# A change to a kernel

A Trainium2 kernel in raw Bass for eight cores. Each change is traced through the code before it is run; then its result is given, and at the end why.

## The inputs

From the reference program:

~~~python
kernel_name = 'mk_adaln_d1_jaxref_r4_1a2336'
~~~

The reference program's inputs, by name, type and shape, before any split over the cores:

~~~text
L0_attn_x: float32 [32, 512, 256]
L0_attn_Wq: float32 [256, 256]
L0_attn_bq: float32 [256]
L0_attn_Wk: float32 [256, 256]
L0_attn_bk: float32 [256]
L0_attn_Wv: float32 [256, 256]
L0_attn_bv: float32 [256]
L0_attn_Wq2: float32 [256, 256]
L0_attn_bq2: float32 [256]
L0_attn_Wk2: float32 [256, 256]
L0_attn_bk2: float32 [256]
L0_attn_Wv2: float32 [256, 256]
L0_attn_bv2: float32 [256]
L0_attn_Wo: float32 [256, 256]
L0_attn_bo: float32 [256]
L0_attn_gamma: float32 [256]
L0_attn_beta: float32 [256]
L0_ffn_w_gate: float32 [704, 256]
L0_ffn_w_up: float32 [704, 256]
L0_ffn_w_down: float32 [256, 704]
L0_c: float32 [32, 256]
L0_wmod: float32 [256, 1536]
~~~

## The kernel

This version passes the check below. Parts that the changes do not touch are left out, as marked.

~~~python
from contextlib import ExitStack
import concourse.bass as bass
from concourse import mybir
F32 = mybir.dt.float32
F32R = mybir.dt.float32r
ALU = mybir.AluOpType
ACT = mybir.ActivationFunctionType
AX = mybir.AxisListType
P = 128
EPS_BLOCK_LN = 1e-5
EPS_ATTN_LN = 1e-3
EPS_QK = 1e-6
# ... lines 13 to 18 left out
MIN_MAX = FP4_MAX * MIN_SCALE
ROUND_K = 2.0 ** 22 - 2.0
# ... lines 21 to 28 stand in the diff
        y_stats:0:0 y_stats:0:1 project_qk:1:0 x1_stats:0:0 project_qk:1:1 modulate:0:0 project_qk:1:2 project_qk:1:3
        modulate:0:1 x_fit:0:0 shift:1:0 shift:1:1 x1_stats:0:1 shift:1:2 x_fill:0:0 shift:1:3 x_fit:0:1 modulate:0:2
        modulate:0:3 x_fit:0:2 x_fill:0:1 stats:2:0 h_fit:0:0.- h_fill:0:0.- x_fill:0:2 y_stats:1:0 y_stats:1:1
# ... lines 32 to 39 left out
        modulate:3:1 y_stats:3:1 h_fit:2:2.- x_fit:3:1 h_fill:2:2.- x1_stats:3:1 x_fill:3:1 h_fit:2:3.- modulate:3:2
        modulate:3:3 h_fill:2:3.- residual:2:0 residual:2:1 x_fit:3:3 h_fit:3:0.- x_fill:3:3 h_fill:3:0.- h_fit:3:1.-
        residual:2:2 h_fill:3:1.- residual:2:3 h_fit:3:2.- residual:3:0 h_fill:3:2.- h_fit:3:3.0 h_fit:3:3.1
# ... lines 43 to 72 stand in the diff
        split_qk_row_low w_max:0:3 w_grid:0:1 set_gates w_scale:0:3 project_qk:0:0 w_invert:0:3 project_qk:0:1
        w_step:0:2 project_qk:0:2 sum_heads:0:1 set_rows project_qk:0:3 set_v split_rows set_bv states:0:0 sum_heads:0:3
        guard_qk:0:0 invert_qk:0:0 fold_v:0:0 fold_v_low:0:0 w_step:0:3 w_grid:0:2 attend:0:0 attend:0:1 stats:1:0
# ... lines 76 to 108 left out
        h_step:3:1.- gate_up:3:2.0 h_grid:3:1.- residual:2:3 gate_up:3:2.1 h_max:3:2.- h_scale:3:2.- h_invert:3:2.-
        turn_tail:3.1:3.3 residual:3:0 h_step:3:2.- h_grid:3:2.- gate_up:3:3.0 h_max:3:3.0 h_scale:3:3.0 h_invert:3:3.0
        gate_up:3:3.1 h_max:3:3.1 h_scale:3:3.1 h_step:3:3.0 h_invert:3:3.1 h_grid:3:3.0 residual:3:1 h_step:3:3.1
# ... lines 112 to 138 stand in the diff
    NB, L, D = x.shape
    T = L // P
    KC = D // P
    GC = gate_up_raw.shape[1] // D
    I = GC * P // 2
# ... lines 144 to 150 left out
    DTAIL = I - (DC - 1) * P
# ... lines 152 to 160 stand in the diff
        def sem(name):
# ... lines 162 to 165 left out
        sel = sb("sel", [P, NB, P], F32R)
        head_mask = sb("head_mask", [P, P])
# ... lines 168 to 174 stand in the diff
        wvT = sb("wvT", [P, KC, D])
# ... lines 176 to 178 left out
        x_in = sb("x_in", [P, T, D])
# ... lines 180 to 214 left out
        gate_s = tmp("gate_s", [NB, 2, D])
# ... lines 216 to 231 stand in the diff
        xq_m = sb("xq_m", [P, 2, XB])
# ... lines 233 to 251 left out
        hq_a = sb("hq_a", [P, I])
# ... lines 253 to 259 stand in the diff
        dn_x, dn_v, dn_a = (tmp(n, [P, NDN]) for n in ("dn_x", "dn_v", "dn_a"))
        set_up.close()
# ... lines 262 to 270 stand in the diff
        qk_bank = bank[2:4]
        qk_banks = [bank[n] for n in (2, 3, 0, 1)]
        g_bank, u_bank, q_bank, d_bank = bank[4], bank[5], bank[6], bank[7]
        LOADS = ["c", "mod_first", "qk", "vec_cols", "vec_rows", "mod_rest", "v", "wo", "gate_up_0", "gate_up_1",
                 "gate_up_2", "down"]
        loaded = {n: sem("loaded_" + n) for n in LOADS}
# ... lines 277 to 290 stand in the diff
            hq_a_ready hq_t_ready hq_g_ready hq_ready hqT_mm hqT_ready tail_h_ready dn_mm f_o_ready out_ready
            stored_0 stored_1""".split()
        S = {n: sem(n) for n in names}
        block = ctx.enter_context(nc.Block())
        def reached(eng, name, b, per, k, back=0):
            value = b * per + (k + 1 - back)
            if value > 0:
                eng.wait_ge(S[name], value)
# ... lines 299 to 324 left out
        def spread(ap):
            return ap.unsqueeze(2).broadcast_to([ap.shape[0], ap.shape[1], FP4_BLOCK])
# ... lines 327 to 344 left out
        def run(engine, steps):
            def number(word):
                if "." in word:
                    return tuple(number(part) for part in word.split("."))
                return None if word == "-" else int(word)
            for entry in ORDER[engine].split():
                name, *which = entry.split(":")
# ... lines 352 to 358 stand in the diff
            def fetch(name, dst, src):
                names = "bcd"[:len(dst.shape) - 1]
                flat = dst.rearrange(f"p {' '.join(names)} -> p ({' '.join(names)})") if len(names) > 1 else dst
                sp.dma_start(flat, src).then_inc(loaded[name], 16)
# ... lines 363 to 369 left out
            sp.dma_start(x_in[:], x_v[0]).then_inc(S["x_loaded"], 16)
# ... lines 371 to 378 left out
            def load(b):
                reached(sp, "norm1_ready", b, T, T - 1, T)
                reached(sp, "xb_ready", b, T, T - 1, T)
                sp.dma_start(x_in[:], x_v[b]).then_inc(S["x_loaded"], 16)
# ... lines 383 to 388 stand in the diff
                elif t % 2 == 1:
                    tiles = slice(t - 1, t + 1)
                else:
# ... lines 392 to 398 stand in the diff
        def _(pool):
# ... lines 400 to 404 left out
            def normaliser(b, n, ve, nm, rstd, nmr, groups, k):
# ... lines 406 to 412 left out
                pool.tensor_tensor(nmr[:, cols], nm[:, cols], rstd[:, cols], ALU.mult).then_inc(S[f"nmr{n}_ready"], 1)
# ... lines 414 to 437 left out
            def set_rows(*_):
                pool.wait_ge(loaded["vec_rows"], 16)
                pool.wait_ge(U["ga_ready"], 1)
                for n, w in enumerate((gamma, beta)):
                    pool.tensor_tensor(rows_f[:, R_G + n * D:R_G + (n + 1) * D], gates[:, 0], w,
                                       ALU.mult).then_inc(U["g_rows_ready"], 1)
            def w_fit(_, piece):
                v, w = (piece_of(a, d, piece) for a, d in ((gu_v, dn_v), (gu_x, dn_x)))
                pool.wait_ge(U["w_r_ready"], piece + 1)
                pool.tensor_tensor(blocks(v), blocks(w), spread(w_r[:, piece_blocks(piece)]),
                                   ALU.mult).then_inc(U["w_v_ready"], 1)
            def w_fill(_, piece):
                q, g = (piece_of(a, d, piece) for a, d in ((gu_a, dn_a), (gu_v, dn_v)))
                pool.wait_ge(U["w_g_ready"], piece + 1)
                pool.tensor_tensor(blocks(q), blocks(g), spread(w_s[:, piece_blocks(piece)]),
                                   ALU.mult).then_inc(U["w_q_ready"], 1)
            def y_stats(b, pair):
                cols = slice(2 * pair, 2 * pair + 2)
                reached(pool, "ve2_ready", b, 2, pair)
                reached(pool, "x1_ready", b, T, 2 * pair + 1, T)
                pool.tensor_tensor(rstd2[:, cols], ve2[:, cols], half_neg[:, cols],
                                   ALU.pow).then_inc(S["rstd2_ready"], 1)
# ... lines 460 to 483 stand in the diff
                reached(pool, "xq_t_ready", b, T, t, 2)
                reached(pool, "xq_a_ready", b, T, t, 2)
                pool.tensor_tensor(tile_blocks(xq_v[:, s]), tile_blocks(h2[:, x_tiles(b, t)]), tile_spread(xq_r[:, s]),
                                   ALU.mult).then_inc(S["xq_v_ready"], x_count(b))
            def x_fill(b, t):
# ... lines 489 to 491 left out
                pool.tensor_tensor(tile_blocks(xq[:, s]), tile_blocks(xq_g[:, s]), tile_spread(xq_ds[:, s]),
                                   ALU.mult).then_inc(S["xq_ready"], x_count(b))
            def h_fit(b, k):
# ... lines 495 to 498 left out
                pool.tensor_tensor(blocks(hq_v[:, t % 2, c]), blocks(hh[:, t % 2, c]), spread(hq_r[:, t % 2, g]),
                                   ALU.mult).then_inc(S["hq_v_ready"], 1)
# ... lines 501 to 506 left out
            def residual(b, t):
# ... lines 508 to 517 left out
        def _(act):
# ... lines 519 to 527 left out
            def stats_join(b, _):
                moments(b, 1, mv1, ve1, nm1, eps_ln[:, 0:1], 1, 0)
            def y_join(b, pair):
# ... lines 531 to 535 left out
            def x1_join(b, pair):
# ... lines 537 to 540 left out
            def set_qk(*_):
                for k in range(KC):
                    act.wait_ge(U["wqk_mm"], k + 1)
                    act.activation(wqk[0][:, k], bank[5 + k][:], ACT.Copy).then_inc(U["wqk_hi_ready"], 1)
            def set_rows(*_):
                act.wait_ge(U["mod_row_mm"], 1)
                act.activation(gate_s[:, 0], bank[4][0:NB, 0:D], ACT.Copy).then_inc(U["gate_in_ready"], 1)
                act.activation(gates[:, 0], bank[4][0:NB, 0:D], ACT.Abs, scale=2.0).then_inc(U["gate_in_ready"], 1)
                act.activation(rows_f[:, R_LN + D:R_LN + 2 * D], bank[4][0:NB, D:2 * D],
                               ACT.Copy).then_inc(U["sb_row_ready"], 1)
                act.wait_ge(U["mod_row_mm"], 2)
                act.activation(gate_s[:, 1], bank[5][0:NB, D:2 * D], ACT.Copy).then_inc(U["gate_in_ready"], 1)
                act.activation(gates[:, 1], bank[5][0:NB, D:2 * D], ACT.Abs, scale=2.0).then_inc(U["gate_in_ready"], 1)
            def set_v(*_):
                act.wait_ge(U["wvT_mm"], 1)
                act.activation(wvT[:], bank[7][:].rearrange("p (c k) -> p c k", c=KC),
# ... lines 557 to 567 stand in the diff
                act.activation(a, v, ACT.Abs, scale=ROUND_K).then_inc(U["w_a_ready"], 1)
            def w_turn(_, unit):
# ... lines 570 to 581 stand in the diff
                act.activation(xn[:, t], x_in[:, t], ACT.Identity, bias=nmr1[:, t:t + 1],
                               scale=rstd1[:, t:t + 1]).then_inc(S["norm1_ready"], 1)
            def turn_h(b, _):
# ... lines 585 to 591 left out
            def project_qk(b, t):
# ... lines 593 to 595 left out
            def spread_r(b, _):
                reached(act, "qks_r_ready", b, 1, 0)
                reached(act, "hT_mm", b, 1, 0)
                act.activation(r_sp[:].rearrange("p t (h e) -> p (t h) e", e=HEAD),
                               spread(qks_r[:].rearrange("p t h -> p (t h)")),
                               ACT.Copy).then_inc(S["r_sp_ready"], 1)
            def turn_r(b, _):
                reached(act, "o_ready", b, KC, KC - 1, KC)
                for n in range(KC):
                    reached(act, "rT_mm", b, KC, n)
                    act.activation(rT[:, n], tr_bank[n][:], ACT.Copy).then_inc(S["rT_ready"], 1)
            def fold_v(b, _):
                reached(act, "wvs_mm", b, 1, 0)
                reached(act, "o_mm", b, KC, KC - 1, KC)
                act.activation(wvs[0][:], qk_bank[1][:].rearrange("p (k e) -> p k e", k=KC),
                               ACT.Copy).then_inc(S["wvs_hi_ready"], 1)
            def modulate(b, t):
                reached(act, "nmr3_ready", b, 2, t // 2)
# ... lines 614 to 640 stand in the diff
                reached(act, "xq_g_ready", b, T, t, 2)
                act.activation(xq_a[:, s], xq_v[:, s], ACT.Abs, scale=ROUND_K).then_inc(S["xq_a_ready"], x_count(b))
            def turn_tail(hidden, x):
# ... lines 644 to 647 left out
                if hidden:
                    b, t = hidden
                    reached(act, "dn_mm", b, 2 * T, 2 * t, 4)
                    act.activation(tailH[:, t % 2], turned_[:, 0:KC], ACT.Copy).then_inc(S["tail_h_ready"], 1)
                if x:
                    b, t = x
                    reached(act, "up_mm", b, 2 * T, 2 * t + 1, 4)
                    act.activation(tailT[0][:, t % 2], turned_[:, KC:], ACT.Copy).then_inc(S["tail_hi_ready"], 1)
# ... lines 656 to 661 left out
            def h_size(b, k):
# ... lines 663 to 666 left out
            def turn_hidden(b, t):
                reached(act, "hqT_mm", b, T, t)
                reached(act, "dn_mm", b, 2 * T, 2 * t + 1, 4)
                act.activation(hqT[:, t % 2], q_bank[:].rearrange("p (k r) -> p k r", r=P),
# ... lines 671 to 678 stand in the diff
        @block.vector
        def _(dve):
# ... lines 681 to 688 left out
            def stats(b, _):
                dve.wait_ge(S["x_loaded"], (b + 1) * 16)
                reached(dve, "mv1_ready", b, T, T - 1, T)
                for t in range(T):
                    dve.bn_stats(stat1[:, t], x_in[:, t]).then_inc(S["bn1_ready"], 1)
            def stats_means(b, _):
                means(b, 1, stat1, mv1, 1, 0)
            def set_c(*_):
                dve.wait_ge(U["c_th_ready"], 1)
                dve.scalar_tensor_tensor(c_u[:], c_th[:], 1.0, c_in[:], ALU.add, ALU.mult).then_inc(U["c_u_ready"], 1)
# ... lines 699 to 730 left out
            def set_rows(*_):
# ... lines 732 to 735 left out
                dve.tensor_tensor(rows_f[:, R_YB:R_YB + D], bank[6][0:NB, 0:D], b_o, ALU.add).then_inc(U["yb_row_ready"], 1)
            def set_gates(*_):
                dve.wait_ge(U["gate_in_ready"], 4)
                dve.tensor_scalar(gate_s[:], gate_s[:], 0.0, -0.5, ALU.is_ge, ALU.add).then_inc(U["gate_sign_ready"], 1)
                dve.wait_ge(U["gate_sign_ready"], 1)
                dve.scalar_tensor_tensor(rows_f[:, R_LN + 2 * D:], gates[:, 1], 0.5, gate_s[:, 1], ALU.max,
                                         ALU.mult).then_inc(U["gb_row_ready"], 1)
                dve.scalar_tensor_tensor(gates[:, 0], gates[:, 0], 0.5, gate_s[:, 0], ALU.max,
                                         ALU.mult).then_inc(U["ga_ready"], 1)
            def set_v(*_):
                for j in range(KC):
                    dve.wait_ge(U["t_v_mm"], 1)
                    dve.tensor_scalar(t_v[:, j], bank[4][:, j * NB:(j + 1) * NB], bv[:, j:j + 1], None,
                                      ALU.add).then_inc(U["t_v_ready"], 1)
            def set_bv(*_):
                for e in range(KC):
                    dve.wait_ge(U["bvT_mm"], 1)
                    dve.tensor_scalar(bvT[:, e], bank[4][:, (KC + e) * NB:(KC + e + 1) * NB], bv2[:, e:e + 1], None,
# ... lines 754 to 760 stand in the diff
                dve.wait_ge(loaded["down" if piece == DOWN else f"gate_up_{piece}"], 16)
                dve.tensor_reduce(out=w_m[:, groups_], in_=blocks(piece_of(gu_x, dn_x, piece)), axis=AX.X, op=ALU.max,
                                  apply_absolute_value=True).then_inc(U["w_m_ready"], 1)
            def w_scale(_, piece):
                groups_ = piece_blocks(piece)
                dve.wait_ge(U["w_m_ready"], piece + 1)
                dve.tensor_scalar(w_d[:, groups_], w_m[:, groups_], *SCALE_DOWN, ALU.mult, ALU.min).then_inc(U["w_d_ready"], 1)
                dve.tensor_scalar(w_s[:, groups_], w_m[:, groups_], *SCALE, ALU.mult, ALU.min).then_inc(U["w_s_ready"], 1)
# ... lines 769 to 772 left out
            def w_step(_, piece):
                t, a, v = (piece_of(g, d, piece) for g, d in ((gu_x, dn_x), (gu_a, dn_a), (gu_v, dn_v)))
                dve.wait_ge(U["w_a_ready"], piece + 1)
                dve.scalar_tensor_tensor(t, a, ROUND_MIN, v, ALU.max, ALU.subtract).then_inc(U["w_t_ready"], 1)
# ... lines 777 to 781 left out
            def w_turn(_, unit):
# ... lines 783 to 785 left out
            def turn_h(b, _):
# ... lines 787 to 796 left out
            def project_qk(b, t):
# ... lines 798 to 810 left out
            def states(b, _):
# ... lines 812 to 817 left out
            def fold_v(b, _):
                reached(dve, "bvs_mm", b, 1, 0)
                dve.tensor_copy(bvs[:], qk_bank[0][:, KC * P:KC * P + KC]).then_inc(S["bvs_ready"], 1)
            def fold_v_low(b, _):
                reached(dve, "wvs_hi_ready", b, 1, 0)
                dve.tensor_tensor(wvs[1][:], qk_bank[1][:].rearrange("p (k e) -> p k e", k=KC),
                                  wvs[0][:].bitcast(F32), ALU.subtract).then_inc(S["wvs_lo_ready"], 1)
            def attend(b, n):
# ... lines 826 to 829 left out
                dve.scalar_tensor_tensor(oT_f[:, n], tr_bank[n][:], bvs[:, n:n + 1], rT[:, n], ALU.add,
                                         ALU.mult).then_inc(S["o_ready"], 1)
# ... lines 832 to 837 left out
                    dve.bn_stats(stat2[:, t], y[t % 2]).then_inc(S["bn2_ready"], 1)
# ... lines 839 to 850 stand in the diff
                reached(dve, "norm3_ready", b, T, tiles[1], T)
                reached(dve, "kept", b, 1, 0, 1)
                for t in tiles:
                    reached(dve, "u_ready", b, T, t)
                    reached(dve, "xb_ready", b, T, t)
                    dve.scalar_tensor_tensor(x1[:, t], y_u[:, t], rstd2[:, t:t + 1], xb[:, t], ALU.mult,
                                             ALU.add).then_inc(S["x1_ready"], 1)
            def x1_stats(b, pair):
                tiles = (2 * pair, 2 * pair + 1)
                reached(dve, "mv3_ready", b, T, tiles[1], T)
                for t in tiles:
                    reached(dve, "x1_ready", b, T, t)
                    dve.bn_stats(stat3[:, t], x1[:, t]).then_inc(S["bn3_ready"], 1)
# ... lines 864 to 914 left out
            def h_scale(b, k):
# ... lines 916 to 919 left out
                dve.tensor_scalar(hq_ds[:, t % 2, g], hq_m[:, g], MIN_MAX, SCALE_DOWN[0], ALU.max,
                                  ALU.mult).then_inc(S["hq_ds_ready"], 1)
# ... lines 922 to 926 left out
            def h_step(b, k):
# ... lines 928 to 930 left out
                dve.scalar_tensor_tensor(hq_t[:, c], hq_a[:, c], ROUND_MIN, hq_v[:, t % 2, c], ALU.max,
                                         ALU.subtract).then_inc(S["hq_t_ready"], 1)
            def h_grid(b, k):
                t, c = k[0], h_cols(k)
                h_reached(dve, "hq_t_ready", b, k)
                dve.scalar_tensor_tensor(hq_g[:, c], hq_a[:, c], ROUND_MIN, hq_t[:, c], ALU.max,
                                         ALU.subtract).then_inc(S["hq_g_ready"], 1)
            def residual(b, t):
# ... lines 939 to 945 stand in the diff
                w_turn=w_turn, stats=stats, turn_h=turn_h, project_qk=project_qk,
                sum_heads=sum_heads, invert_qk=invert_qk, states=states, fold_v=fold_v, fold_v_low=fold_v_low,
                attend=attend, y_gain=y_gain, y_add=y_add, y_stats=y_stats, x1_stats=x1_stats,
# ... lines 949 to 954 left out
        def _(pe):
# ... lines 956 to 1002 left out
            def set_v(*_):
# ... lines 1004 to 1015 left out
            def set_bv(*_):
# ... lines 1017 to 1021 left out
            def w_turn(_, unit):
                pe.wait_ge(U["w_q_ready"], min(unit, DOWN) + 1)
                if unit == 0:
                    pe.wait_ge(U["cb_row_ready"], 1)
                    pe.wait_ge(U["gate_in_ready"], 4)
                    pe.wait_ge(U["bvT_ready"], KC)
                elif unit == 1:
                    pe.wait_ge(U["yb_row_ready"], 1)
                    pe.wait_ge(U["wvT_ready"], 1)
# ... lines 1031 to 1035 left out
                for n, (dst, _) in enumerate(turned(unit)):
# ... lines 1037 to 1041 left out
                    else:
                        j = 2 * (unit - DOWN) + n
                        for k in range(KC):
                            first = k * I + min(j * P, I - P)
# ... lines 1046 to 1059 stand in the diff
                        pe.wait_ge(U["consts_ready"], 1)
                    for k in range(KC):
                        last = pe.transpose(tr_bank[k][:, t * P:(t + 1) * P], xn[:, t, k * P:(k + 1) * P], ident[:])
                last.then_inc(S["hT_mm"], 1)
            def project_qk(b, t):
# ... lines 1065 to 1080 left out
            def states(b, _):
# ... lines 1082 to 1085 left out
                last.then_inc(S["s_mm"], 1)
# ... lines 1087 to 1093 stand in the diff
                    last.then_inc(S["rT_mm"], 1)
            def fold_v(b, _):
                reached(pe, "s_ready", b, 1, 0)
                if b == 0:
                    pe.wait_ge(U["wvT_ready"], 1)
                    pe.wait_ge(U["bvT_ready"], KC)
# ... lines 1100 to 1108 left out
            def attend(b, n):
# ... lines 1110 to 1115 left out
                group(tr_bank[n][:], pairs).then_inc(S["o_mm"], 1)
            def project_o(b, t):
# ... lines 1118 to 1128 left out
                        pe.matmul(y[:, k * P:(k + 1) * P], part[:, k, tile], identr[:], start=False, stop=False,
                                  skip_group_check=True)
# ... lines 1131 to 1140 stand in the diff
                b, per, k, *back = event
# ... lines 1142 to 1176 left out
            def turn_hidden(b, t):
# ... lines 1178 to 1187 left out
            def down(b, th_):
# ... lines 1189 to 1194 left out
                for j in range(DH) if h == 0 else range(DH, DC):
                    a = hqT[:, t % 2, j] if h == 0 else tailH[:, t % 2, j - DH]
                    last = pe.matmul(d_bank[:, 0:D], a, wdn[:, j], start=j == DH, stop=j == DH - 1)
# ... lines 1198 to 1205 stand in the diff
    import numpy as np
# ... lines 1207 to 1240 left out
~~~

## The check

Each version is built for the chip and then run in the instruction-level simulator with its race detector on. The run must end, and the outputs must be finite and agree with the reference within bounds. A version can fail by a data race, a semaphore race, a deadlock, NaN or inf, wrong values, a read of memory that it has not written, or a refusal by the build. The simulator fills memory that was never written with NaN and refuses most reads of bytes that still belong to an earlier tile.

## Change 1, to the kernel above

~~~diff
--- before.py
+++ after.py
@@ -21,8 +21,8 @@
 ROUND_MIN = 2.0 ** 22 + 2.0
 ORDER = {
     "sync": """
-        shift:0:3 shift:1:3 shift:2:3 residual:0:3 residual:0:1 residual:1:3 residual:1:1 residual:2:3 residual:2:1
-        residual:3:2 residual:3:1 residual:3:3""",
+        store_rows spread:0:0 spread:1:0 spread_gb shift:0:3 shift:1:3 spread:2:0 shift:2:3 spread:3:0 residual:0:3
+        residual:0:1 residual:1:3 residual:1:1 residual:2:3 residual:2:1 residual:3:2 residual:3:1 residual:3:3""",
     "gpsimd": """
         w_fit:0:0 stats:0:0 w_fit:0:1 w_fill:0:0 w_fit:0:2 set_rows project_qk:0:0 project_qk:0:1 w_fit:0:3
         project_qk:0:2 project_qk:0:3 w_fill:0:1 shift:0:0 shift:0:1 shift:0:2 shift:0:3 stats:1:0 w_fill:0:2 w_fill:0:3
@@ -43,30 +43,30 @@
         h_fill:3:3.0 h_fill:3:3.1 residual:3:1 residual:3:2 residual:3:3""",
     "scalar": """
         set_c w_size:0:0 stats_join:0:0 norm:0:0 norm:0:1 set_qk norm:0:2 norm:0:3 w_size:0:1 turn_h:0:0 set_rows
-        project_qk:0:0 w_size:0:2 project_qk:0:1 project_qk:0:2 project_qk:0:3 split_rows set_v w_size:0:3 spread_g:0:0
-        spread_r:0:0 fold_v:0:0 turn_r:0:0 w_turn:0:0 stats_join:1:0 w_turn:0:1 spread_ln:0:0 norm:1:0 norm:1:1 norm:1:2
-        norm:1:3 turn_h:1:0 y_join:0:0 w_turn:0:2 w_turn:0:3 y_join:0:1 project_qk:1:0 project_qk:1:1 x1_join:0:0
-        modulate:0:0 project_qk:1:2 project_qk:1:3 keep:0:0 modulate:0:1 w_turn:0:4 x1_join:0:1 spread_g:1:0
-        spread_r:1:0 x_size:0:0 fold_v:1:0 turn_r:1:0 keep_late:0:0 turn_tail:-:0.0 modulate:0:2 modulate:0:3 x_size:0:1
-        gate_up:0:0.0 w_turn:0:5 gate_up:0:0.1 stats_join:2:0 x_size:0:2 spread_ln:1:0 norm:2:0 turn_tail:-:0.1 norm:2:1
-        norm:2:2 norm:2:3 h_size:0:0.- gate_up:0:1.0 turn_h:2:0 gate_up:0:1.1 y_join:1:0 y_join:1:1 turn_hidden:0:0
-        project_qk:2:0 project_qk:2:1 turn_tail:0.0:0.2 h_size:0:1.- project_qk:2:2 x1_join:1:0 project_qk:2:3
-        gate_up:0:2.0 modulate:1:0 x_size:0:3 modulate:1:1 gate_up:0:2.1 turn_hidden:0:1 spread_g:2:0 turn_tail:0.1:0.3
-        x1_join:1:1 fold_v:2:0 h_size:0:2.- spread_r:2:0 gate_up:0:3.0 modulate:1:2 x_size:1:1 turn_r:2:0 gate_up:0:3.1
-        turn_hidden:0:2 modulate:1:3 turn_tail:0.2:1.0 gate_up:1:0.0 h_size:0:3.- gate_up:1:0.1 keep:1:0 turn_hidden:0:3
-        stats_join:3:0 spread_ln:2:0 y_join:2:0 turn_tail:0.3:1.1 norm:3:0 norm:3:1 h_size:1:0.- norm:3:2 gate_up:1:1.0
-        norm:3:3 y_join:2:1 turn_h:3:0 x_size:1:3 gate_up:1:1.1 turn_hidden:1:0 project_qk:3:0 turn_tail:1.0:1.2
-        project_qk:3:1 h_size:1:1.- x1_join:2:0 project_qk:3:2 modulate:2:0 project_qk:3:3 gate_up:1:2.0 turn_hidden:1:1
-        modulate:2:1 gate_up:1:2.1 x1_join:2:1 turn_tail:1.1:1.3 spread_r:3:0 spread_g:3:0 modulate:2:2 h_size:1:2.-
-        gate_up:1:3.0 modulate:2:3 x_size:2:1 fold_v:3:0 keep_late:1:0 turn_r:3:0 gate_up:1:3.1 turn_hidden:1:2
-        turn_tail:1.2:2.0 h_size:1:3.- gate_up:2:0.0 gate_up:2:0.1 turn_hidden:1:3 keep:2:0 turn_tail:1.3:2.1 x_size:2:3
-        gate_up:2:1.0 y_join:3:0 h_size:2:0.- gate_up:2:1.1 turn_hidden:2:0 turn_tail:2.0:2.2 h_size:2:1.- x1_join:3:0
-        modulate:3:0 gate_up:2:2.0 spread_ln:3:0 gate_up:2:2.1 modulate:3:1 turn_hidden:2:1 y_join:3:1 turn_tail:2.1:2.3
-        h_size:2:2.- gate_up:2:3.0 x_size:3:1 gate_up:2:3.1 x1_join:3:1 modulate:3:2 turn_tail:2.2:3.0 keep_late:2:0
-        modulate:3:3 h_size:2:3.- gate_up:3:0.0 turn_hidden:2:2 gate_up:3:0.1 turn_tail:2.3:3.1 x_size:3:3 h_size:3:0.-
-        turn_hidden:2:3 gate_up:3:1.0 gate_up:3:1.1 keep:3:0 turn_tail:3.0:3.2 turn_hidden:3:0 h_size:3:1.-
-        gate_up:3:2.0 gate_up:3:2.1 turn_tail:3.1:3.3 h_size:3:2.- gate_up:3:3.0 turn_hidden:3:1 keep_late:3:0
-        gate_up:3:3.1 h_size:3:3.0 turn_tail:3.2:- turn_hidden:3:2 h_size:3:3.1 turn_tail:3.3:- turn_hidden:3:3""",
+        project_qk:0:0 w_size:0:2 project_qk:0:1 project_qk:0:2 project_qk:0:3 split_rows set_v w_size:0:3 spread_r:0:0
+        fold_v:0:0 turn_r:0:0 w_turn:0:0 stats_join:1:0 w_turn:0:1 norm:1:0 norm:1:1 norm:1:2 norm:1:3 turn_h:1:0
+        y_join:0:0 w_turn:0:2 w_turn:0:3 y_join:0:1 project_qk:1:0 project_qk:1:1 x1_join:0:0 modulate:0:0
+        project_qk:1:2 project_qk:1:3 keep:0:0 modulate:0:1 w_turn:0:4 x1_join:0:1 spread_r:1:0 x_size:0:0 fold_v:1:0
+        turn_r:1:0 keep_late:0:0 turn_tail:-:0.0 modulate:0:2 modulate:0:3 x_size:0:1 gate_up:0:0.0 w_turn:0:5
+        gate_up:0:0.1 stats_join:2:0 x_size:0:2 norm:2:0 turn_tail:-:0.1 norm:2:1 norm:2:2 norm:2:3 h_size:0:0.-
+        gate_up:0:1.0 turn_h:2:0 gate_up:0:1.1 y_join:1:0 y_join:1:1 turn_hidden:0:0 project_qk:2:0 project_qk:2:1
+        turn_tail:0.0:0.2 h_size:0:1.- project_qk:2:2 x1_join:1:0 project_qk:2:3 gate_up:0:2.0 modulate:1:0 x_size:0:3
+        modulate:1:1 gate_up:0:2.1 turn_hidden:0:1 turn_tail:0.1:0.3 x1_join:1:1 fold_v:2:0 h_size:0:2.- spread_r:2:0
+        gate_up:0:3.0 modulate:1:2 x_size:1:1 turn_r:2:0 gate_up:0:3.1 turn_hidden:0:2 modulate:1:3 turn_tail:0.2:1.0
+        gate_up:1:0.0 h_size:0:3.- gate_up:1:0.1 keep:1:0 turn_hidden:0:3 stats_join:3:0 y_join:2:0 turn_tail:0.3:1.1
+        norm:3:0 norm:3:1 h_size:1:0.- norm:3:2 gate_up:1:1.0 norm:3:3 y_join:2:1 turn_h:3:0 x_size:1:3 gate_up:1:1.1
+        turn_hidden:1:0 project_qk:3:0 turn_tail:1.0:1.2 project_qk:3:1 h_size:1:1.- x1_join:2:0 project_qk:3:2
+        modulate:2:0 project_qk:3:3 gate_up:1:2.0 turn_hidden:1:1 modulate:2:1 gate_up:1:2.1 x1_join:2:1
+        turn_tail:1.1:1.3 spread_r:3:0 modulate:2:2 h_size:1:2.- gate_up:1:3.0 modulate:2:3 x_size:2:1 fold_v:3:0
+        keep_late:1:0 turn_r:3:0 gate_up:1:3.1 turn_hidden:1:2 turn_tail:1.2:2.0 h_size:1:3.- gate_up:2:0.0
+        gate_up:2:0.1 turn_hidden:1:3 keep:2:0 turn_tail:1.3:2.1 x_size:2:3 gate_up:2:1.0 y_join:3:0 h_size:2:0.-
+        gate_up:2:1.1 turn_hidden:2:0 turn_tail:2.0:2.2 h_size:2:1.- x1_join:3:0 modulate:3:0 gate_up:2:2.0
+        gate_up:2:2.1 modulate:3:1 turn_hidden:2:1 y_join:3:1 turn_tail:2.1:2.3 h_size:2:2.- gate_up:2:3.0 x_size:3:1
+        gate_up:2:3.1 x1_join:3:1 modulate:3:2 turn_tail:2.2:3.0 keep_late:2:0 modulate:3:3 h_size:2:3.- gate_up:3:0.0
+        turn_hidden:2:2 gate_up:3:0.1 turn_tail:2.3:3.1 x_size:3:3 h_size:3:0.- turn_hidden:2:3 gate_up:3:1.0
+        gate_up:3:1.1 keep:3:0 turn_tail:3.0:3.2 turn_hidden:3:0 h_size:3:1.- gate_up:3:2.0 gate_up:3:2.1
+        turn_tail:3.1:3.3 h_size:3:2.- gate_up:3:3.0 turn_hidden:3:1 keep_late:3:0 gate_up:3:3.1 h_size:3:3.0
+        turn_tail:3.2:- turn_hidden:3:2 h_size:3:3.1 turn_tail:3.3:- turn_hidden:3:3""",
     "vector": """
         set_c w_max:0:0 w_scale:0:0 w_invert:0:0 w_step:0:0 stats:0:0 stats_means:0:0 w_max:0:1 set_sa w_scale:0:1
         w_invert:0:1 set_qk w_grid:0:0 w_step:0:1 turn_h:0:0 w_max:0:2 set_qk_row w_scale:0:2 split_qk_row w_invert:0:2
@@ -112,27 +112,26 @@
         h_grid:3:3.1 residual:3:2 residual:3:3""",
     "tensor": """
         set_c set_qk turn_h:0:0 set_qk_row set_rows project_qk:0:0 project_qk:0:1 project_qk:0:2 project_qk:0:3 set_v
-        states:0:0 set_bv spread_g:0:0 w_turn:0:0 fold_v:0:0 w_turn:0:1 turn_r:0:0 attend:0:0 attend:0:1 spread_ln:0:0
-        project_o:0:0 project_o:0:1 project_o:0:2 project_o:0:3 turn_h:1:0 w_turn:0:2 w_turn:0:3 project_qk:1:0
-        project_qk:1:1 project_qk:1:2 project_qk:1:3 spread_g:1:0 w_turn:0:4 states:1:0 fold_v:1:0 turn_r:1:0 w_turn:0:5
-        attend:1:0 turn_tail:-:0.0 attend:1:1 gate_up:0:0.0 project_o:1:0 gate_up:0:0.1 spread_ln:1:0 project_o:1:1
-        turn_tail:-:0.1 project_o:1:2 project_o:1:3 turn_h:2:0 gate_up:0:1.0 gate_up:0:1.1 turn_hidden:0:0
-        project_qk:2:0 turn_tail:0.0:0.2 project_qk:2:1 project_qk:2:2 project_qk:2:3 gate_up:0:2.0 spread_g:2:0
-        down:0:0.1 gate_up:0:2.1 turn_hidden:0:1 states:2:0 turn_tail:0.1:0.3 down:0:0.0 fold_v:2:0 down:0:1.1
-        down:0:1.0 gate_up:0:3.0 turn_r:2:0 gate_up:0:3.1 turn_hidden:0:2 attend:2:0 turn_tail:0.2:1.0 attend:2:1
-        gate_up:1:0.0 project_o:2:0 gate_up:1:0.1 spread_ln:2:0 project_o:2:1 turn_hidden:0:3 project_o:2:2
-        turn_tail:0.3:1.1 project_o:2:3 down:0:2.1 gate_up:1:1.0 turn_h:3:0 gate_up:1:1.1 down:0:2.0 turn_hidden:1:0
-        project_qk:3:0 project_qk:3:1 down:0:3.1 turn_tail:1.0:1.2 project_qk:3:2 project_qk:3:3 gate_up:1:2.0
-        down:0:3.0 turn_hidden:1:1 gate_up:1:2.1 turn_tail:1.1:1.3 down:1:0.1 spread_g:3:0 states:3:0 gate_up:1:3.0
+        states:0:0 set_bv w_turn:0:0 fold_v:0:0 w_turn:0:1 turn_r:0:0 attend:0:0 attend:0:1 project_o:0:0 project_o:0:1
+        project_o:0:2 project_o:0:3 turn_h:1:0 w_turn:0:2 w_turn:0:3 project_qk:1:0 project_qk:1:1 project_qk:1:2
+        project_qk:1:3 w_turn:0:4 states:1:0 fold_v:1:0 turn_r:1:0 w_turn:0:5 attend:1:0 turn_tail:-:0.0 attend:1:1
+        gate_up:0:0.0 project_o:1:0 gate_up:0:0.1 project_o:1:1 turn_tail:-:0.1 project_o:1:2 project_o:1:3 turn_h:2:0
+        gate_up:0:1.0 gate_up:0:1.1 turn_hidden:0:0 project_qk:2:0 turn_tail:0.0:0.2 project_qk:2:1 project_qk:2:2
+        project_qk:2:3 gate_up:0:2.0 down:0:0.1 gate_up:0:2.1 turn_hidden:0:1 states:2:0 turn_tail:0.1:0.3 down:0:0.0
+        fold_v:2:0 down:0:1.1 down:0:1.0 gate_up:0:3.0 turn_r:2:0 gate_up:0:3.1 turn_hidden:0:2 attend:2:0
+        turn_tail:0.2:1.0 attend:2:1 gate_up:1:0.0 project_o:2:0 gate_up:1:0.1 project_o:2:1 turn_hidden:0:3
+        project_o:2:2 turn_tail:0.3:1.1 project_o:2:3 down:0:2.1 gate_up:1:1.0 turn_h:3:0 gate_up:1:1.1 down:0:2.0
+        turn_hidden:1:0 project_qk:3:0 project_qk:3:1 down:0:3.1 turn_tail:1.0:1.2 project_qk:3:2 project_qk:3:3
+        gate_up:1:2.0 down:0:3.0 turn_hidden:1:1 gate_up:1:2.1 turn_tail:1.1:1.3 down:1:0.1 states:3:0 gate_up:1:3.0
         fold_v:3:0 down:1:0.0 turn_r:3:0 gate_up:1:3.1 down:1:1.1 attend:3:0 turn_hidden:1:2 attend:3:1
         turn_tail:1.2:2.0 down:1:1.0 gate_up:2:0.0 gate_up:2:0.1 turn_hidden:1:3 project_o:3:0 turn_tail:1.3:2.1
         down:1:2.1 project_o:3:1 gate_up:2:1.0 project_o:3:2 gate_up:2:1.1 down:1:2.0 turn_hidden:2:0 project_o:3:3
-        turn_tail:2.0:2.2 down:1:3.1 down:1:3.0 spread_ln:3:0 gate_up:2:2.0 gate_up:2:2.1 turn_hidden:2:1 down:2:0.1
-        turn_tail:2.1:2.3 down:2:0.0 gate_up:2:3.0 gate_up:2:3.1 down:2:1.1 turn_hidden:2:2 turn_tail:2.2:3.0 down:2:1.0
-        gate_up:3:0.0 gate_up:3:0.1 down:2:2.1 turn_tail:2.3:3.1 turn_hidden:2:3 down:2:2.0 gate_up:3:1.0 down:2:3.1
-        gate_up:3:1.1 down:2:3.0 turn_tail:3.0:3.2 turn_hidden:3:0 gate_up:3:2.0 gate_up:3:2.1 down:3:0.1
-        turn_tail:3.1:3.3 down:3:0.0 gate_up:3:3.0 down:3:1.1 turn_hidden:3:1 gate_up:3:3.1 turn_hidden:3:2
-        turn_tail:3.2:- down:3:1.0 down:3:2.1 down:3:2.0 turn_tail:3.3:- turn_hidden:3:3 down:3:3.1 down:3:3.0""",
+        turn_tail:2.0:2.2 down:1:3.1 down:1:3.0 gate_up:2:2.0 gate_up:2:2.1 turn_hidden:2:1 down:2:0.1 turn_tail:2.1:2.3
+        down:2:0.0 gate_up:2:3.0 gate_up:2:3.1 down:2:1.1 turn_hidden:2:2 turn_tail:2.2:3.0 down:2:1.0 gate_up:3:0.0
+        gate_up:3:0.1 down:2:2.1 turn_tail:2.3:3.1 turn_hidden:2:3 down:2:2.0 gate_up:3:1.0 down:2:3.1 gate_up:3:1.1
+        down:2:3.0 turn_tail:3.0:3.2 turn_hidden:3:0 gate_up:3:2.0 gate_up:3:2.1 down:3:0.1 turn_tail:3.1:3.3 down:3:0.0
+        gate_up:3:3.0 down:3:1.1 turn_hidden:3:1 gate_up:3:3.1 turn_hidden:3:2 turn_tail:3.2:- down:3:1.0 down:3:2.1
+        down:3:2.0 turn_tail:3.3:- turn_hidden:3:3 down:3:3.1 down:3:3.0""",
 }
 def adaln_block(nc, x, c_cols, mod_first, mod_rest, qk_pack, v_pack, wo_raw, vec_cols, vec_rows, gate_up_raw,
                 down_raw, out):
@@ -152,9 +151,11 @@
     WARM_UP = 12
     assert DC - DH == KC and L % P == 0 and D == 2 * P and 2 * I == P * GC and HALF <= 512 and NB <= 32 and T == 4
     R_QK, R_YB, R_G, R_LN, R_END = 0, 2 * D, 3 * D, 5 * D, 8 * D
+    R_PE = R_G
     LO_ROW = 64
     x_v = x.rearrange("b (p t) d -> b p t d", t=T)
     out_v = out.rearrange("b (p t) d -> b p t d", t=T)
+    spread_rows = nc.dram_tensor("spread_rows", [NB, R_END - R_G], F32, kind="Internal").ap()
     with ExitStack() as ctx:
         def sb(name, shape, dt=F32, scope=ctx):
             return scope.enter_context(nc.sbuf_tensor(name, shape, dt))
@@ -168,7 +169,9 @@
         half_neg = sb("half_neg", [P, T])
         neg_one = sb("neg_one", [P, 1])
         eps_ln = sb("eps_ln", [P, 2])
-        rows = sb("rows", [P, R_END], F32R)
+        bc = sb("bc", [P, 2, 4 * D])
+        gb_bc = sb("gb_bc", [P, NB, D])
+        rows = sb("rows", [P, R_PE], F32R)
         caT = sb("caT", [P, KC, NB])
         bvT = sb("bvT", [P, KC, NB])
         wqk = [sb(f"wqk_{n}", [P, KC, 2 * D], F32R) for n in ("hi", "lo")]
@@ -216,16 +219,13 @@
         rows_f = tmp("rows_f", [NB, R_END])
         set_up.close()
         s_f = sb("s_f", [P, KC, P])
-        g_bc = sb("g_bc", [P, 2 * D])
         xb = sb("xb", [P, T, D])
         rT = sb("rT", [P, KC, L])
         wvs = [sb(f"wvs_{n}", [P, KC, D], F32R) for n in ("hi", "lo")]
         bvs = sb("bvs", [P, KC])
         oT_f = sb("oT_f", [P, KC, L])
         y_u = sb("y_u", [P, T, D])
-        x1g = sb("x1g", [P, T * D + D])
-        x1 = x1g[:, 0:T * D].rearrange("p (t d) -> p t d", t=T)
-        ln_bc = sb("ln_bc", [P, 2 * D])
+        x1 = sb("x1", [P, T, D])
         x2n = sb("x2n", [P, 2, D])
         h2m = sb("h2m", [P, 2, D])
         h2 = sb("h2", [P, T, D])
@@ -253,7 +253,7 @@
         hq_t = sb("hq_t", [P, I])
         hq_g = hq_t
         hq = sb("hq", [P, 2, I])
-        x1k = sb("x1k", [P, T * D + D])
+        x1k = sb("x1k", [P, T, D])
         tailT = [sb("tailT_hi", [P, 2, KC, P], F32R)]
         tailH = sb("tailH", [P, 2, KC, P])
         set_up = ExitStack()
@@ -262,9 +262,8 @@
         hqT = sb("hqT", [P, 2, DH, P])
         f_o = sb("f_o", [P, 2, D])
         y_out = sb("y_out", [P, T, D])
-        x1l = sb("x1l", [P, 3 * D])
-        x1r = [x1k[:, t * D:(t + 1) * D] for t in range(2)] + [x1l[:, t * D:(t + 1) * D] for t in range(2)]
-        gb_bc = [x1k[:, T * D:]] * 2 + [x1l[:, 2 * D:]] * 2
+        x1l = sb("x1l", [P, 2, D])
+        x1r = [x1k[:, t] for t in range(2)] + [x1l[:, t] for t in range(2)]
         tailT.append(sb("tailT_lo", [P, 2, KC, P], F32R))
         bank = [ctx.enter_context(nc.psum_tensor(f"bank{n}", [P, 512], F32)) for n in range(8)]
         tr_bank = bank[0:2]
@@ -277,14 +276,14 @@
         U = {n: sem(n) for n in """warm_ready pool_step consts_ready c_th_ready c_u_ready silu_ready mod_cols_mm sa_ready ca_ready
             sa_hi_ready sa_lo_ready wqk_mm wqk_hi_ready wqk_lo_ready qk_row_mm qk_row_ready qk_row_hi_ready
             qk_row_lo_ready mod_row_mm gate_in_ready sb_row_ready cb_row_ready yb_row_ready gate_sign_ready
-            ga_ready gb_row_ready g_rows_ready rows_hi_ready rows_lo_ready wvT_mm wvT_ready t_v_mm t_v_ready
+            ga_ready gb_row_ready g_rows_ready rows_hi_ready rows_lo_ready rows_stored gb_loaded wvT_mm wvT_ready t_v_mm t_v_ready
             bvT_mm bvT_ready w_m_ready w_s_ready w_d_ready w_r_ready w_v_ready w_a_ready
             w_t_ready w_g_ready w_q_ready w_mm w_hi_ready w_lo_ready""".split()}
-        names = """x_loaded bn1_ready mv1_ready ve1_ready nm1_ready rstd1_ready nmr1_ready norm1_ready g_mm g_bc_ready
+        names = """x_loaded bn1_ready mv1_ready ve1_ready nm1_ready rstd1_ready nmr1_ready norm1_ready bc_loaded
             xb_ready hT_mm hT_hi_ready hT_lo_ready qk_mm e_ready f_ready prod_ready qks_ready qks_e_ready
             qks_r_ready r_sp_ready s_mm s_ready rT_mm rT_ready wvs_mm bvs_mm wvs_hi_ready wvs_lo_ready bvs_ready
             o_mm o_ready y_mm bn2_ready mv2_ready ve2_ready rstd2_ready
-            u_ready x1_ready ln_mm gb_mm ln_bc_ready gb_ready kept kept_late bn3_ready
+            u_ready x1_ready kept kept_late bn3_ready
             mv3_ready ve3_ready nm3_ready rstd3_ready nmr3_ready norm3_ready h2m_ready h2_ready xq_m_ready
             xq_ds_ready xq_r_ready xq_v_ready xq_a_ready xq_t_ready xq_g_ready xq_ready tail_mm tail_hi_ready
             tail_lo_ready gate_mm up_mm sg_ready hh_ready hq_m_ready hq_ds_ready hq_r_ready hq_v_ready
@@ -352,7 +351,7 @@
                 b, k = map(number, which or ("0", "0"))
                 steps[name](b, k)
         def attention_set_up(eng):
-            for done, value in (("rows_lo_ready", 1), ("bvT_ready", KC), ("wvT_ready", 1)):
+            for done, value in (("rows_lo_ready", 1), ("rows_stored", 16), ("bvT_ready", KC), ("wvT_ready", 1)):
                 eng.wait_ge(U[done], value)
         @block.sync
         def _(sp):
@@ -383,6 +382,21 @@
             def load_next(b, t):
                 if t == T - 1 and (b + 1 < NB):
                     load(b + 1)
+            def store_rows(*_):
+                sp.wait_ge(U["g_rows_ready"], 2)
+                sp.wait_ge(U["cb_row_ready"], 1)
+                sp.wait_ge(U["sb_row_ready"], 1)
+                sp.wait_ge(U["gb_row_ready"], 1)
+                sp.dma_start(spread_rows, rows_f[:, R_G:]).then_inc(U["rows_stored"], 16)
+            def spread(b, _):
+                sp.wait_ge(U["rows_stored"], 16)
+                reached(sp, "u_ready", b, T, T - 1, 2 * T)
+                reached(sp, "xb_ready", b, T, T - 1, 2 * T)
+                reached(sp, "h2_ready", b, T, T - 1, 2 * T)
+                sp.dma_start(bc[:, b % 2], spread_rows[b:b + 1, 0:4 * D].broadcast_to([P, 4 * D])).then_inc(S["bc_loaded"], 16)
+            def spread_gb(*_):
+                sp.wait_ge(U["rows_stored"], 16)
+                sp.dma_start(gb_bc[:], spread_rows[:, 4 * D:].unsqueeze(0).broadcast_to([P, NB, D])).then_inc(U["gb_loaded"], 16)
             def store(b, t):
                 if (b, t // 2) == (NB - 1, T // 2 - 1):
                     tiles = slice(t, t + 1)
@@ -392,7 +406,7 @@
                     return
                 reached(sp, "out_ready", b, T, t)
                 sp.dma_start(out_v[b][:, tiles], y_out[:, tiles]).then_inc(S[f"stored_{t // 2}"], 16)
-            run("sync", dict(shift=load_next, residual=store))
+            run("sync", dict(store_rows=store_rows, spread=spread, spread_gb=spread_gb, shift=load_next, residual=store))
             for pair in range(2):
                 sp.wait_ge(S[f"stored_{pair}"], 16 * (NB + (pair == 1)))
         @block.gpsimd
@@ -460,24 +474,22 @@
             def x1_stats(b, pair):
                 normaliser(b, 3, ve3, nm3, rstd3, nmr3, 2, pair)
             def shift(b, t):
-                if b == 0 and t == 0:
-                    attention_set_up(pool)
-                reached(pool, "g_bc_ready", b, 1, 0)
+                pool.wait_ge(S["bc_loaded"], 16 * (b + 1))
                 reached(pool, "x1_ready", b, T, t, T)
-                pool.tensor_tensor(xb[:, t], x_in[:, t], g_bc[:, D:], ALU.add).then_inc(S["xb_ready"], 1)
+                pool.tensor_tensor(xb[:, t], x_in[:, t], bc[:, b % 2, D:2 * D], ALU.add).then_inc(S["xb_ready"], 1)
             def project_qk(b, t):
                 reached(pool, "f_ready", b, T, t)
                 reached(pool, "qks_ready", b, T, t, 2)
                 pool.tensor_tensor(qk_prod[:, t % 2], f_qk[:, t, 0:D], f_qk[:, t, D:],
                                    ALU.mult).then_inc(S["prod_ready"], 1)
             def modulate(b, t):
-                reached(pool, "ln_bc_ready", b, 1, 0)
+                pool.wait_ge(S["bc_loaded"], 16 * (b + 1))
                 reached(pool, "norm3_ready", b, T, t)
                 reached(pool, "h2_ready", b, T, t, 2)
-                pool.tensor_tensor(h2m[:, t % 2], x2n[:, t % 2], ln_bc[:, 0:D], ALU.mult).then_inc(S["h2m_ready"], 1)
+                pool.tensor_tensor(h2m[:, t % 2], x2n[:, t % 2], bc[:, b % 2, 2 * D:3 * D], ALU.mult).then_inc(S["h2m_ready"], 1)
                 reached(pool, "h2m_ready", b, T, t)
                 reached(pool, "xq_m_ready", b, T, t, T)
-                pool.tensor_tensor(h2[:, t], h2m[:, t % 2], ln_bc[:, D:], ALU.add).then_inc(S["h2_ready"], 1)
+                pool.tensor_tensor(h2[:, t], h2m[:, t % 2], bc[:, b % 2, 3 * D:], ALU.add).then_inc(S["h2_ready"], 1)
             def x_fit(b, t):
                 s = x_slots(b, t)
                 reached(pool, "xq_r_ready", b, T, t)
@@ -557,11 +569,8 @@
                                ACT.Copy).then_inc(U["wvT_ready"], 1)
             def split_rows(*_):
                 act.wait_ge(U["yb_row_ready"], 1)
-                act.wait_ge(U["cb_row_ready"], 1)
-                act.wait_ge(U["gb_row_ready"], 1)
-                act.wait_ge(U["g_rows_ready"], 2)
                 act.wait_ge(U["consts_ready"], 1)
-                act.activation(rows[0:NB, R_YB:], rows_f[:, R_YB:], ACT.Copy).then_inc(U["rows_hi_ready"], 1)
+                act.activation(rows[0:NB, R_YB:], rows_f[:, R_YB:R_PE], ACT.Copy).then_inc(U["rows_hi_ready"], 1)
             def w_size(_, piece):
                 a, v = (piece_of(g, d, piece) for g, d in ((gu_a, dn_a), (gu_v, dn_v)))
                 act.wait_ge(U["w_v_ready"], piece + 1)
@@ -570,12 +579,6 @@
                 act.wait_ge(U["w_mm"], unit + 1)
                 for src, parts in turned(unit):
                     act.activation(parts[0], src, ACT.Copy).then_inc(U["w_hi_ready"], 1)
-            def spread_g(b, _):
-                if b == 0:
-                    attention_set_up(act)
-                reached(act, "g_mm", b, 1, 0)
-                reached(act, "x1_ready", b, T, T - 1, T)
-                act.activation(g_bc[:], tr_bank[0][:], ACT.Copy).then_inc(S["g_bc_ready"], 1)
             def norm(b, t):
                 reached(act, "nmr1_ready", b, 1, 0)
                 reached(act, "rT_mm", b, KC, KC - 1, KC)
@@ -614,27 +617,19 @@
                 reached(act, "h2m_ready", b, T, t, 2)
                 act.activation(x2n[:, t % 2], x1[:, t], ACT.Identity, bias=nmr3[:, t:t + 1],
                                scale=rstd3[:, t:t + 1]).then_inc(S["norm3_ready"], 1)
-            def spread_ln(b, _):
-                reached(act, "ln_mm", b, 1, 0)
-                reached(act, "h2_ready", b, T, T - 1, T)
-                act.activation(ln_bc[:], tr_bank[0][:], ACT.Copy).then_inc(S["ln_bc_ready"], 1)
-                reached(act, "gb_mm", b, 1, 0)
-                reached(act, "kept", b, 1, 0, 1)
-                act.activation(x1g[:, T * D:], tr_bank[1][:, 0:D], ACT.Copy).then_inc(S["gb_ready"], 1)
             def keep(b, _):
                 if b == 0:
                     act.wait_ge(U["w_mm"], DOWN)
                 reached(act, "x1_ready", b, T, T - 1)
-                reached(act, "gb_ready", b, 1, 0)
                 reached(act, "out_ready", b, T, 1, T)
                 reached(act, "kept_late", b, 1, 0, 1)
-                act.activation(x1k[:], x1g[:], ACT.Copy).then_inc(S["kept"], 1)
+                act.activation(x1k[:], x1[:], ACT.Copy).then_inc(S["kept"], 1)
             def keep_late(b, _):
                 if b == 0:
                     act.wait_ge(U["w_mm"], UNITS)
                 reached(act, "kept", b, 1, 0)
                 reached(act, "out_ready", b, T, T - 1, T)
-                act.activation(x1l[:], x1k[:, 2 * D:], ACT.Copy).then_inc(S["kept_late"], 1)
+                act.activation(x1l[:], x1k[:, 2:], ACT.Copy).then_inc(S["kept_late"], 1)
             def x_size(b, t):
                 s = x_slots(b, t)
                 reached(act, "xq_v_ready", b, T, t)
@@ -671,8 +666,8 @@
                                ACT.Copy).then_inc(S["hqT_ready"], 1)
             run("scalar", dict(
                 set_c=set_c, set_qk=set_qk, set_rows=set_rows, set_v=set_v, split_rows=split_rows,
-                w_size=w_size, w_turn=w_turn, spread_g=spread_g, norm=norm, turn_h=turn_h, project_qk=project_qk,
-                spread_r=spread_r, turn_r=turn_r, fold_v=fold_v, spread_ln=spread_ln, keep=keep,
+                w_size=w_size, w_turn=w_turn, norm=norm, turn_h=turn_h, project_qk=project_qk,
+                spread_r=spread_r, turn_r=turn_r, fold_v=fold_v, keep=keep,
                 keep_late=keep_late, modulate=modulate, x_size=x_size, turn_tail=turn_tail,
                 gate_up=gate_up, h_size=h_size, turn_hidden=turn_hidden, stats_join=stats_join, y_join=y_join,
                 x1_join=x1_join))
@@ -754,7 +749,7 @@
                                       ALU.add).then_inc(U["bvT_ready"], 1)
             def split_rows(*_):
                 dve.wait_ge(U["rows_hi_ready"], 1)
-                dve.tensor_tensor(rows[LO_ROW:LO_ROW + NB, R_YB:], rows_f[:, R_YB:], rows[0:NB, R_YB:].bitcast(F32),
+                dve.tensor_tensor(rows[LO_ROW:LO_ROW + NB, R_YB:], rows_f[:, R_YB:R_PE], rows[0:NB, R_YB:].bitcast(F32),
                                   ALU.subtract).then_inc(U["rows_lo_ready"], 1)
             def w_max(_, piece):
                 groups_ = piece_blocks(piece)
@@ -839,12 +834,12 @@
             def y_means(b, pair):
                 means(b, 2, stat2, mv2, 2, pair)
             def y_gain(b, pair):
-                reached(dve, "g_bc_ready", b, 1, 0)
+                dve.wait_ge(S["bc_loaded"], 16 * (b + 1))
                 for t in (2 * pair, 2 * pair + 1):
                     reached(dve, "mv2_ready", b, T, t)
                     reached(dve, "x1_ready", b, T, t, T)
                     dve.scalar_tensor_tensor(y_u[:, t], qk_bank[pair][:, t % 2 * D:(t % 2 + 1) * D], mv2[:, t, 0:1],
-                                             g_bc[:, 0:D], ALU.subtract, ALU.mult).then_inc(S["u_ready"], 1)
+                                             bc[:, b % 2, 0:D], ALU.subtract, ALU.mult).then_inc(S["u_ready"], 1)
             def y_add(b, pair):
                 tiles = (2 * pair, 2 * pair + 1)
                 reached(dve, "rstd2_ready", b, 2, pair)
@@ -939,7 +934,9 @@
                 reached(dve, "dn_mm", b, 2 * T, 2 * t + 1)
                 reached(dve, "kept" if t < 2 else "kept_late", b, 1, 0)
                 reached(dve, "out_ready", b, T, t, 2)
-                dve.tensor_tensor(f_o[:, t % 2], d_bank[:, 0:D], gb_bc[t], ALU.mult).then_inc(S["f_o_ready"], 1)
+                if b == 0 and t == 0:
+                    dve.wait_ge(U["gb_loaded"], 16)
+                dve.tensor_tensor(f_o[:, t % 2], d_bank[:, 0:D], gb_bc[:, b], ALU.mult).then_inc(S["f_o_ready"], 1)
             run("vector", dict(
                 set_c=set_c, set_qk=set_qk, set_qk_row=set_qk_row, set_rows=set_rows, set_gates=set_gates,
                 set_v=set_v, set_bv=set_bv, split_rows=split_rows, w_scale=w_scale, w_step=w_step, w_grid=w_grid,
@@ -1046,14 +1043,8 @@
                             last = pe.transpose(d_bank[:, (j % 2 * KC + k) * P:(j % 2 * KC + k + 1) * P],
                                                 dn_a[:, first:first + P], ident[:])
                 last.then_inc(U["w_mm"], 1)
-            def spread_g(b, _):
-                reached(pe, "f_ready", b, T, 2)
-                if b == 0:
-                    pe.wait_ge(U["rows_lo_ready"], 1)
-                pe.matmul(tr_bank[0][:], sel[:, b], rows[:, R_G:R_G + 2 * D], start=True, stop=True).then_inc(S["g_mm"], 1)
             def turn_h(b, _):
-                reached(pe, "ln_bc_ready", b, 1, 0, 1)
-                reached(pe, "gb_ready", b, 1, 0, 1)
+                reached(pe, "o_ready", b, KC, KC - 1, KC)
                 for t in range(T):
                     reached(pe, "norm1_ready", b, T, t)
                     if b == 0 and t == 0:
@@ -1087,7 +1078,6 @@
             def turn_r(b, _):
                 reached(pe, "r_sp_ready", b, 1, 0)
                 reached(pe, "f_ready", b, T, T - 1)
-                reached(pe, "g_bc_ready", b, 1, 0)
                 for n in range(KC):
                     for t in range(T):
                         last = pe.transpose(tr_bank[n][:, t * P:(t + 1) * P], r_sp[:, t, n * P:(n + 1) * P], ident[:])
@@ -1131,10 +1121,6 @@
                 for n in range(KC):
                     last = pe.matmul(y, oT_f[:, n, tile], wo[:, n], start=False, stop=n == KC - 1)
                 last.then_inc(S["y_mm"], 1)
-            def spread_ln(b, _):
-                reached(pe, "o_ready", b, KC, KC - 1)
-                pe.matmul(tr_bank[0][:], sel[:, b], rows[:, R_LN:R_LN + 2 * D], start=True, stop=True).then_inc(S["ln_mm"], 1)
-                pe.matmul(tr_bank[1][:, 0:D], sel[:, b], rows[:, R_LN + 2 * D:], start=True, stop=True).then_inc(S["gb_mm"], 1)
             def turn_tail(hidden, x):
                 turned_, late = tail_bank(x), tail_bank(x) is not q_bank
                 event = tail_event(hidden, x)
@@ -1198,8 +1184,8 @@
                 last.then_inc(S["dn_mm"], 1)
             run("tensor", dict(
                 set_c=set_c, set_qk=set_qk, set_qk_row=set_qk_row, set_rows=set_rows, set_v=set_v, set_bv=set_bv,
-                w_turn=w_turn, spread_g=spread_g, turn_h=turn_h, project_qk=project_qk, states=states, turn_r=turn_r,
-                fold_v=fold_v, attend=attend, project_o=project_o, spread_ln=spread_ln, turn_tail=turn_tail,
+                w_turn=w_turn, turn_h=turn_h, project_qk=project_qk, states=states, turn_r=turn_r,
+                fold_v=fold_v, attend=attend, project_o=project_o, turn_tail=turn_tail,
                 gate_up=gate_up, turn_hidden=turn_hidden, down=down))
 NCORES = 8
 def kernel(**inputs):
~~~

### Trace

1. Hunks in order.
- ORDER: sync gains `store_rows spread:0:0 spread:1:0 spread_gb`, later `spread:2:0` and `spread:3:0`. Scalar and tensor lose `spread_g` and `spread_ln`.
- Constants: `R_PE = R_G`, and a DRAM tensor `spread_rows` [NB, 5D].
- Buffers: new `bc` [P,2,4D] and `gb_bc` [P,NB,D]; `rows` shrinks to 3D; `g_bc`, `ln_bc` and the D-wide tails of `x1g`, `x1k`, `x1l` go.
- Semaphores: `rows_stored`, `gb_loaded`, `bc_loaded` come; `g_mm`, `g_bc_ready`, `ln_mm`, `gb_mm`, `ln_bc_ready`, `gb_ready` go.
- `attention_set_up` gains `rows_stored`; two printed calls to it go.
- Sync gets three DMA functions. Pool `shift` and `modulate`, and DVE `y_gain` and `residual`, read the new buffers.
- ACT `split_rows` and `keep` lose waits. PE `turn_h` waits for `o_ready`; `turn_r` loses `g_bc_ready`.

2. Layout. With D = 256, `rows_f[:, R_G:]` is columns 768 to 2047, 1280 wide, equal to `R_END - R_G`. In `spread_rows`, 0:D is gate×gamma, D:2D gate×beta, 2D:4D the columns at `R_LN` (D of them written by ACT as `sb_row`), and 4D:5D the gb row. `y_gain` takes 0:D, `shift` D:2D, `modulate` 2D:3D and then 3D:4D. These match the old halves of `g_bc` and `ln_bc`, so the indices are right.

3. Is the DRAM bounce ordered? `store_rows` waits `g_rows_ready` 2, `cb_row_ready`, `sb_row_ready` and `gb_row_ready`, one for each row. The writer of `cb_row` stands in left-out lines 732 to 735. Each reading DMA waits `rows_stored` 16, the full increment of a lone DMA on that semaphore. The Trainium skill's DMA page gives exactly this wait as the ordering for a DMA that reads what another wrote. The bounce closes.

4. `split_rows` now touches only 2D:3D. `rows[0:NB, R_YB:]` is D wide and so is `rows_f[:, R_YB:R_PE]`. That row is written by the DVE instruction incrementing `yb_row_ready`, which ACT still awaits, so the dropped waits covered columns it no longer reads.

5. Reuse of `bc`. `spread(b)` waits for b·4 + 4 − 8 on `u_ready`, `xb_ready` and `h2_ready`: −4 at b=0, 0 at b=1, 4 at b=2, 8 at b=3. Slot 0 is refilled only after all four tiles of batch 0 were used by `y_gain`, `shift` and `modulate`. `h2` waits for `h2m`, so the 2D:3D read is covered. Slot 1 at b=3 is covered by 8 in the same way.

6. Can sync stall the others? `spread:2:0` precedes `shift:2:3` (load of batch 3), and needs only batch 0's h2. `spread:3:0` needs batch 1's h2 and precedes `residual:0:3`, the first store. In the scalar list `modulate:1:3` follows `turn_hidden:0:2`, well before any batch 1 residual. `y_out` can be held by the late store, but batch 1's h2 does not depend on batch 1's residual. No cycle appears.

7. The loads themselves. Trace of sync at the start:
- `store_rows` issues; sync then waits `rows_stored` 16.
- `spread(0,_)`: the three `reached` values are −4, so no wait; it issues the DMA to `bc[:, 0]` with `.then_inc(S["bc_loaded"], 16)`.
- `spread(1,_)`: `rows_stored` is already 16 and the `reached` values are 0, so no wait; it issues the DMA to `bc[:, 1]`, incrementing the same `bc_loaded` by 16.
Nothing between them waits on `bc_loaded`. Both are therefore in flight together on every schedule.

8. Who waits at the intermediate value? Pool's `shift(0,0)`: `pool.wait_ge(S["bc_loaded"], 16 * (b + 1))` with b=0 is 16. DVE's `y_gain(0,0)` also waits for 16, and Pool's `modulate(0,·)` again. The total after both DMAs is 32, so 16 is partway. Does being on one SP queue settle that the first 16 belong to `spread(0)`? The Trainium skill's DMA page says no: each of up to 16 engines posts its own +1, completion is not FIFO per issuing engine, and two DMAs in flight on one semaphore let an early wait pass on the later one's increments. With 128 partitions on the destination, and whatever split the source's broadcast dimension gives, the mixture remains possible.

9. Do other uses of a shared DMA semaphore here have that form? `x_loaded` is incremented once per batch, and `load(b)` first waits for `norm1_ready` and `xb_ready` of the earlier batch, whose producers waited for its load. `loaded[...]` is one semaphore per load. `stored_1` gets two unordered increments in the last batch, but the final wait there is for the total 16·5. So `bc_loaded` at 16 differs: a partial count with two open producers.

10. Later trips. At b=1 the wait is 32. `spread(2)` issues after `u_ready` 4, `xb_ready` 4 and `h2_ready` 4, which rest on the 16 wait and not on `spread(1)`'s landing, so 32 may mix DMAs 1 and 2 as well. At b=3 the wait is 64, the full total, and is sound.

11. The removed `attention_set_up(pool)`. `xb` moves to 1024..5119 B past the start of the closed set-up scope. `bc_loaded` implies `rows_stored`, yet not `rows_lo_ready`, `bvT_ready` or `wvT_ready`. Is a set-up tensor with late readers below those bytes? The allocations are in left-out lines 180 to 214, so this stays open. On ACT, `fold_v` waits `wvs_mm`, and PE's `fold_v` waits `wvT_ready` and `bvT_ready`.

12. PSUM. `turn_h` waits `o_ready` of the previous batch, which is DVE's last read of `tr_bank` in `attend`. `turn_r` still waits `f_ready`; the ACT reader it also waited for is gone. No bank loses a live guard.

13. `residual` multiplies PSUM `d_bank` by SBUF `gb_bc[:, b]`, one PSUM input only. `gb_loaded` has a single DMA and a wait for 16, so it is sound. `keep` copies [P,T,D] to the same shape; `x1k[:, 2:]` is [P,2,D], as is `x1l`. The broadcast DMAs repeat only their source, which that page allows.

14. Space: `bc` and `gb_bc` add 12288 B (NB = 4), `rows` gives 5120 B back, and the rest 7168 B; the net is 0. The peak cannot be formed from the printed lines.

15. Weighing. The certain fault is in steps 7 to 10: the wait for 16 on `bc_loaded` can be met by increments of either of two DMAs in flight, irrespective of timing. The possible data race on `xb` in step 11 rests on unseen allocation and ranks lower. A wait/increment detector is expected to stop at the first `bc_loaded` wait; the residual chance of passing lies in the simulator treating one queue's DMAs as completing in order. The forecast is a semaphore race.

Verdict before the run: it fails with a semaphore race (chance of passing: 17 in 100).

### Result

The version failed with a semaphore race.

~~~text
SemaphoreRace: Pool (I-187) waits for semaphore $169 bc_loaded >= 16, which can be met by SP (I-71) (incremented it to 16) and also by SP (I-73) (incremented it to 32): on hardware the wait may pass after either.
~~~

## Trying a fix

Steps 7 and 8 found it: SP I-71 is `spread(0)` (to 16), I-73 `spread(1)` (to 32), Pool I-187 likely `shift(0, 0)`. Each `bc` slot needs its own semaphore, because making `spread(1)` wait would leave `spread(2)` unordered against `spread(1)`.

~~~diff
--- before.py
+++ after.py
@@ -280,5 +280,5 @@
             bvT_mm bvT_ready w_m_ready w_s_ready w_d_ready w_r_ready w_v_ready w_a_ready
             w_t_ready w_g_ready w_q_ready w_mm w_hi_ready w_lo_ready""".split()}
-        names = """x_loaded bn1_ready mv1_ready ve1_ready nm1_ready rstd1_ready nmr1_ready norm1_ready bc_loaded
+        names = """x_loaded bn1_ready mv1_ready ve1_ready nm1_ready rstd1_ready nmr1_ready norm1_ready bc_loaded_0 bc_loaded_1
             xb_ready hT_mm hT_hi_ready hT_lo_ready qk_mm e_ready f_ready prod_ready qks_ready qks_e_ready
             qks_r_ready r_sp_ready s_mm s_ready rT_mm rT_ready wvs_mm bvs_mm wvs_hi_ready wvs_lo_ready bvs_ready
@@ -394,5 +394,5 @@
                 reached(sp, "xb_ready", b, T, T - 1, 2 * T)
                 reached(sp, "h2_ready", b, T, T - 1, 2 * T)
-                sp.dma_start(bc[:, b % 2], spread_rows[b:b + 1, 0:4 * D].broadcast_to([P, 4 * D])).then_inc(S["bc_loaded"], 16)
+                sp.dma_start(bc[:, b % 2], spread_rows[b:b + 1, 0:4 * D].broadcast_to([P, 4 * D])).then_inc(S[f"bc_loaded_{b % 2}"], 16)
             def spread_gb(*_):
                 sp.wait_ge(U["rows_stored"], 16)
@@ -475,5 +475,5 @@
                 normaliser(b, 3, ve3, nm3, rstd3, nmr3, 2, pair)
             def shift(b, t):
-                pool.wait_ge(S["bc_loaded"], 16 * (b + 1))
+                pool.wait_ge(S[f"bc_loaded_{b % 2}"], 16 * (b // 2 + 1))
                 reached(pool, "x1_ready", b, T, t, T)
                 pool.tensor_tensor(xb[:, t], x_in[:, t], bc[:, b % 2, D:2 * D], ALU.add).then_inc(S["xb_ready"], 1)
@@ -484,5 +484,5 @@
                                    ALU.mult).then_inc(S["prod_ready"], 1)
             def modulate(b, t):
-                pool.wait_ge(S["bc_loaded"], 16 * (b + 1))
+                pool.wait_ge(S[f"bc_loaded_{b % 2}"], 16 * (b // 2 + 1))
                 reached(pool, "norm3_ready", b, T, t)
                 reached(pool, "h2_ready", b, T, t, 2)
@@ -835,5 +835,5 @@
                 means(b, 2, stat2, mv2, 2, pair)
             def y_gain(b, pair):
-                dve.wait_ge(S["bc_loaded"], 16 * (b + 1))
+                dve.wait_ge(S[f"bc_loaded_{b % 2}"], 16 * (b // 2 + 1))
                 for t in (2 * pair, 2 * pair + 1):
                     reached(dve, "mv2_ready", b, T, t)
~~~

Each slot now counts 16, then 32. The refill follows `u_ready`, `xb_ready` and `h2_ready` of the batch two back, whose producers waited for the slot's first 16, so no wait has two open producers. One semaphore is added and no space. The main risk is a hidden data race on `xb` or another reused set-up buffer, since the removed `attention_set_up` calls guarded allocations that are left out. Chance of passing: 75 in 100.

The patched version passed the check.

The run confirms that one semaphore per slot of `bc` cures the race, with both loads still free to overlap; no chip run was made. The cause's reason, "would leave `spread(2)` unordered against `spread(1)`", is false: `shift:1:3` precedes `spread:2:0` on sync, and its `load(2)` waits for `xb_ready` 8, behind Pool's old wait for 32. By the code, a wait on sync for `bc_loaded` 16 before `spread(1)` would therefore also have ordered every count, without letting the two loads overlap; that was not run, and "needs its own semaphore" is too strong. The feared race on reused set-up buffers, a guess at left-out allocations, was not reported.

## Why change 1 failed

The deciding rule is on the Trainium skill's DMA page: each engine posts its own part of the count, completion is not FIFO per issuing engine, and where two DMAs in flight share a semaphore, a wait for less than their total can pass before the earlier one has landed. The page reports partly stale data from such sharing on trn2, so a chip would be exposed too. The earlier kernel spread these rows by matmul into `g_bc` and `ln_bc` and had no such semaphore.

The trace in hindsight. Steps 7 and 8 decided it, by the true cause. Step 10 is false about the wait for 32: only the first two DMAs could have been issued before Pool passed it, so 32 was their full total. `shift:2:3` guards the wait for 48 in the same way, through `xb_ready` 12. Only the wait for 16 was a partial count. One overstatement is step 7's "in flight together on every schedule"; the code orders neither DMA after the other, so they may overlap, but nothing forces it.

Step 11 rested on left-out allocations. The patched version also lacks `attention_set_up(pool)` in `shift`, and the check passed. Step 3 left the writer of `cb_row_ready` unseen, and step 14 left the space peak open; the failing version built and ran, so space is settled.

To carry over. Where several DMAs increment one semaphore and a wait asks for less than their total, check whether a DMA that the wait does not count can be in flight before the counted increments have arrived; one semaphore per in-flight slot, refilled only after its readers, keeps each count unambiguous.
